# A change to a kernel

A Trainium2 kernel in raw Bass. Each change is traced through the code before it is run; then its result is given, and at the end why.

## The inputs

From the reference program:

~~~python
kernel_name = 'mk_seq_preln_d1_jaxref_r4_f49497'
_drawn_inputs = setup_inputs
def setup_inputs(seed: int=0):
    np.random.seed(seed)
    _w = jnp.asarray
    def _L0_attn_setup():
        import jax, jax.numpy as jnp
        import numpy as np
        D_MODEL = 512
        GN_EPS = 1e-05
        key = jax.random.key(seed)
        ks = jax.random.split(key, 6)
        B, T, D = (4, 512, D_MODEL)
        s = 1.0 / np.sqrt(D)
        return {'x': jax.random.normal(ks[0], (B, T, D), dtype=jnp.float32), 'Wr': jax.random.normal(ks[1], (D, D), dtype=jnp.float32) * s, 'Wk': jax.random.normal(ks[2], (D, D), dtype=jnp.float32) * s, 'Wv': jax.random.normal(ks[3], (D, D), dtype=jnp.float32) * s, 'Wo': jax.random.normal(ks[4], (D, D), dtype=jnp.float32) * s, 'decay': jnp.ones((D,), dtype=jnp.float32) * 0.99, 'gn_weight': jnp.ones((D,), dtype=jnp.float32), 'gn_bias': jnp.zeros((D,), dtype=jnp.float32)}
    _L0_attn_in = _L0_attn_setup()
    def _L0_ffn_setup():
        import jax, jax.numpy as jnp
        import numpy as np
        E = 64
        K = 4
        H = 512
        I = 384
        C = 64
        B, S = (1, 512)
        key = jax.random.key(seed)
        ks = jax.random.split(key, 8)
        sh = 1.0 / np.sqrt(H).astype(np.float32)
        si = 1.0 / np.sqrt(I).astype(np.float32)
        return {'x': jax.random.normal(ks[0], (B, S, H), jnp.float32), 'w_router': jax.random.normal(ks[1], (E, H), jnp.float32) * sh, 'w_gate': jax.random.normal(ks[2], (E, H, I), jnp.float32) * sh, 'w_up': jax.random.normal(ks[3], (E, H, I), jnp.float32) * sh, 'w_down': jax.random.normal(ks[4], (E, I, H), jnp.float32) * si, 'w_sh_gate': jax.random.normal(ks[5], (H, I), jnp.float32) * sh, 'w_sh_up': jax.random.normal(ks[6], (H, I), jnp.float32) * sh, 'w_sh_down': jax.random.normal(ks[7], (I, H), jnp.float32) * si}
    _L0_ffn_in = _L0_ffn_setup()
    _d = {'L0_attn_x': _L0_attn_in['x'], 'L0_attn_Wr': _L0_attn_in['Wr'], 'L0_attn_Wk': _L0_attn_in['Wk'], 'L0_attn_Wv': _L0_attn_in['Wv'], 'L0_attn_Wo': _L0_attn_in['Wo'], 'L0_attn_decay': _L0_attn_in['decay'], 'L0_attn_gn_weight': _L0_attn_in['gn_weight'], 'L0_attn_gn_bias': _L0_attn_in['gn_bias'], 'L0_ffn_w_router': _L0_ffn_in['w_router'], 'L0_ffn_w_gate': _L0_ffn_in['w_gate'], 'L0_ffn_w_up': _L0_ffn_in['w_up'], 'L0_ffn_w_down': _L0_ffn_in['w_down'], 'L0_ffn_w_sh_gate': _L0_ffn_in['w_sh_gate'], 'L0_ffn_w_sh_up': _L0_ffn_in['w_sh_up'], 'L0_ffn_w_sh_down': _L0_ffn_in['w_sh_down']}
    _x0 = _d['L0_attn_x']
    _d['L0_attn_x'] = jax.random.normal(jax.random.fold_in(jax.random.key(seed), 1), (2, 1024, 512), dtype=_x0.dtype)
    del _x0
    return _d
def setup_inputs(seed=0):
    import zlib
    import numpy as np
    out = dict(_drawn_inputs(seed))
    spreads = {'L0_attn_decay': (0.9900000095367432, 0.2),
     'L0_attn_gn_weight': (1.0, 0.2),
     'L0_attn_gn_bias': (0.0, 0.1)}
    factors = {}
    for name, (base, spread) in spreads.items():
        noise = np.random.default_rng([zlib.crc32(name.encode()), seed]).standard_normal(out[name].shape)
        drawn = base * np.exp(spread * noise) if base else spread * noise
        out[name] = jnp.asarray(drawn.astype(out[name].dtype))
    for name, factor in factors.items():
        out[name] = (out[name] * factor).astype(out[name].dtype)
    return out
~~~

## The kernel

This version passes the check below. Parts that the changes do not touch are left out, as marked.

~~~python
from contextlib import ExitStack
import concourse.bass as bass
from concourse import mybir
F32 = mybir.dt.float32
F32R = mybir.dt.float32r
U32 = mybir.dt.uint32
I32 = mybir.dt.int32
ALU = mybir.AluOpType
ACT = mybir.ActivationFunctionType
AX = mybir.AxisListType
P = 128
SEQS, T, D = 2, 1024, 512
TOKENS = SEQS * T
KC = D // P
TILES = T // P
HALF = 512
STEPS = KC * T // HALF
E, TOPK, I, C = 64, 4, 384, 64
IC = I // P
# ... lines 20 to 27 left out
ADD = 16
ADDS = 5 * ADD
def moe_block(nc, x, wr, wk, wv, wo, decay, gn_w, gn_b, w_router, w_gate, w_up, w_down,
# ... lines 31 to 33 left out
    with ExitStack() as ctx:
# ... lines 35 to 38 left out
        bank = [ctx.enter_context(nc.psum_tensor(f"bank{i}", [P, 512], F32)) for i in range(8)]
        ps_r, ps_k, ps_v, ps_t = bank[0:2], bank[2:4], bank[4:6], bank[6:8]
        ps_y, ps_l, ps_mean = [ps_r[0], ps_v[0], ps_r[1], ps_v[1]], ps_k, ps_k[1]
        ps_g, ps_u, ps_xt, ps_ht, ps_d = bank[0:2], bank[2:4], bank[4], bank[5], bank[6:8]
# ... lines 43 to 58 left out
        dec = tile("dec", [P, 5, KC])
# ... lines 60 to 65 left out
        w_hi, w_lo = ([tile(f"{n}_{part}", [P, KC, D], F32R, at=w_at[0] + (3 * side + i) * 2 * K4)
# ... lines 67 to 75 left out
        scale, inv = tile("scale", [P, KC, T], at=scale_at), tile("inv", [P, KC, T], at=inv_at)
        out_hi, out_lo = (tile(f"out_{n}", [P, KC, T], F32R, at=out_at + i * 4 * K4) for i, n in enumerate(("hi", "lo")))
        raw = [tile(f"{n}_raw", [P, KC, D], at=out_at + i * 2 * K4) for i, n in enumerate(("wr", "wv", "wk", "wo"))]
# ... lines 79 to 84 left out
        pos_i = tile("pos_i", [P, T], I32, at=st_at)
        xin_at, xn_at, xw_at = room(K4), room(K4), room(K4)
        xin = [tile(f"xin{u}", [P, D], at=xin_at + u * 2048) for u in range(2)]
        xn = [tile(f"xn{u}", [P, D], at=xn_at + u * 2048) for u in range(2)]
# ... lines 89 to 97 left out
        mv = [tile(f"mv{u}", [P, 2]) for u in range(4)]
        var_eps = [tile(f"var_eps{u}", [P, 1]) for u in range(4)]
        rstd = [tile(f"rstd{u}", [P, 1]) for u in range(4)]
# ... lines 101 to 125 left out
        xS = tile("xS", [P, KC, P])
        sg = [tile(f"sg{n}", [P, I]) for n in range(3)]
        gu = [tile(f"gu{n}", [P, I]) for n in range(3)]
# ... lines 129 to 131 left out
        yS = tile("yS", [P, D])
# ... lines 133 to 145 left out
        sh_gu = [sh_sb[:, w, :].rearrange("p (c n) -> p c n", c=KC) for w in range(2)]
# ... lines 147 to 149 left out
        def need(eng, s, v):
            if not isinstance(v, int) or v > 0:
                eng.wait_ge(s, v)
        dec_in, vectors_in = sem("dec_in"), sem("vectors_in")
        raw_in = [sem(f"raw_in{i}") for i in range(4)]
        router_in = sem("router_in")
        sh_full = sem("sh_full")
        ident_steps = sem("ident_steps")
        const_ready = sem("const_ready")
        setup = sem("setup")
        power_ready, inv_made = sem("power_ready"), sem("inv_made")
        hi_ready, lo_ready = sem("hi_ready"), sem("lo_ready")
# ... lines 162 to 164 left out
        var_ready, rstd_ready = sem("var_ready"), sem("rstd_ready")
        xn_ready = sem("xn_ready")
        xn_turned = sem("xn_turned")
# ... lines 168 to 195 left out
        xS_full = sem("xS_full")
        g_ready, u_ready, sg_ready, gu_ready, gu_turned, guT_ready, d_ready = (
            [sem(f"{n}{u}") for u in range(3)]
            for n in ("g_ready", "u_ready", "sg_ready", "gu_ready", "gu_turned", "guT_ready", "d_ready"))
        yA_ready, yB_ready, yS_ready = sem2("yA_ready"), sem2("yB_ready"), sem("yS_ready")
        added = sem("added")
        def xin_place(n):
            if n < TILES and n not in (4, 5):
                i = n % 6
                return ring[i], ring_full[i], 16 * (n // 6 + 1)
            return xin[n % 2], xin_full[n % 2], 16 * ((n - 4) // 2 + 1 - (n >= TILES))
        def xc_place(n):
# ... lines 208 to 213 stand in the diff
            def then(self, ins, apart=False):
                self.n += 1
                ins.then_inc(self.s, 1)
                self.eng.wait_ge(self.s, self.base + self.n)
                if apart:
                    self.eng.nop(nofuse=True)
# ... lines 220 to 223 left out
        def _(sp):
            def load_x(n, place):
                dst, full, _ = place(n)
                sp.dma_start(dst[:, :], x[n * P:(n + 1) * P, :]).then_inc(full, 16)
            def wait(s, v):
                need(sp, s, v)
                if not isinstance(v, int):
                    sp.nop(nofuse=True)
            def load_matrix(j, r, u, k):
                wait((g_ready, u_ready, d_ready)[k][1 - u], j - 1 + u)
                m = j * 6 + (u * 3 + k)
                for n in range(2 * PIECES):
# ... lines 236 to 241 left out
                    src = (w_gate, w_up, w_down)[k][bass.ds(j * 4 + (u * 2 + e), 1)].rearrange("a (p c) n -> (a p) (c n)", p=P)
                    sp.dma_start(slot(r, u)[:, e, k, cols], src[:, cols]).then_inc(w_full[n], 16)
            def load_shared_tile(j):
                wait(u_ready[2], j)
                sp.dma_start(xS[:, :, :].rearrange("p c t -> p (c t)"),
                             xt_dram[bass.ds(j, 1)].rearrange("a p n -> (a p) n")).then_inc(xS_full, 16)
            for n in range(2):
                load_x(n, xin_place)
            sp.dma_start(dec[:, 0, :], decay.rearrange("(p c) -> p c", c=KC)).then_inc(dec_in, 16)
            for n in range(2, 4):
# ... lines 252 to 262 stand in the diff
                load_x(n, xin_place)
            sp.wait_ge(xn_ready, TILES)
            for n in range(RING):
                load_x(n, xc_place)
            for n in range(RING, TILES):
                sp.wait_ge(xn_ready, TILES + n - RING + 1)
                load_x(TILES + n - 2, xin_place)
                sp.wait_ge(x2_stored[n % RING], 16)
                sp.wait_ge(xw_ready, n - RING + 1)
                load_x(n, xc_place)
            for n in range(2 * TILES - 2, 2 * TILES):
                sp.wait_ge(xn_ready, n - 1)
                load_x(n, xin_place)
# ... lines 276 to 283 left out
            for k, w in enumerate((sh_gate, sh_up, sh_down)):
                sp.dma_start(sh_sb[:, k, :], w.rearrange("(p c) n -> p (c n)", p=P)).then_inc(sh_full, 16)
            sp.wait_ge(y_ready, 2 * TILES)
            sp.wait_ge(logit_ready, 2 * TILES)
            for i in range(4):
                sp.wait_ge(xwT_stored[i], 16 * SEQS * TILES // 4)
            load_shared_tile(0)
# ... lines 291 to 299 stand in the diff
            with sp.Fori(0, (GROUPS - 4) // 3) as i:
                for n in range(3):
                    group(i * 3 + (n + 1), (n + 1) % 3)
# ... lines 303 to 305 left out
        def _(pool):
            seq = Steps(pool, pool_seq)
            pool.iota(pos_i[:, :], pattern=[[1, T]], base=0, channel_multiplier=0).then_inc(const_ready, 1)
# ... lines 309 to 313 left out
            norms = [0]
            def powers(count):
                for _ in range(count):
                    n = norms[0]
                    pool.wait_ge(var_ready, n + 1)
                    pool.tensor_tensor(rstd[n % 4][:, :], var_eps[n % 4][:, :], minus_half[:, :],
                                       ALU.pow).then_inc(rstd_ready, 1)
                    norms[0] += 1
# ... lines 322 to 333 stand in the diff
                t = slice(h * HALF, (h + 1) * HALF)
                pool.wait_ge(vcopy_done, s + 1)
                if b == 0:
                    pool.wait_ge(inv_ready, s + 1)
                pool.tensor_tensor(v_sb[u][:, :], v_sb[u][:, :], inv[:, c, t], ALU.mult).then_inc(vscaled, 1)
                pool.wait_ge(sig_done, s + 1)
                pool.tensor_tensor(r_sb[u][:, :], r_sb[u][:, :], scale[:, c, t], ALU.mult).then_inc(rscaled, 1)
            def out_low(s):
# ... lines 342 to 344 left out
                pool.tensor_tensor(out_lo[:, c, t], r_sb[u][:, :], out_hi[:, c, t].bitcast(F32),
                                   ALU.subtract).then_inc(outlo_done, 1)
            def add_row(n):
# ... lines 348 to 351 left out
                pool.tensor_tensor(x2[n][:, :], x2[n][:, :], row[:, :], ALU.add).then_inc(xrow_done, 1)
            def mask_weights(b):
                pool.wait_ge(exp_done, b + 1)
                pool.wait_ge(mask_ready, 2 * (b + 1))
                pool.tensor_tensor(wgt[:, :, :], wgt[:, :, :], mask[:, :, :], ALU.mult).then_inc(masked, 1)
            def scale_weights(b):
# ... lines 358 to 363 stand in the diff
                               wgt[:, :, :]).then_inc(wgt_stored, 16)
            for s in range(STEPS):
                scale_step(s)
                if s < 2:
                    powers(1)
                if s == 1:
                    pool.memset(logits[:, :, E:], SENTINEL)
                    pool.memset(pick8[:, :, TOPK:], SENTINEL)
                    pool.iota(ramp[:, :], pattern=[[-1, HALF]], base=TOKENS, channel_multiplier=0,
# ... lines 373 to 387 stand in the diff
                scale_step(s)
                if s > STEPS:
                    out_low(s - 1)
# ... lines 391 to 396 left out
            powers(1)
            add_row(TILES)
            add_row(TILES + 1)
            for n in range(TILES, 2 * TILES):
                powers(1)
# ... lines 402 to 406 left out
            def gather(j, u):
                need(pool, xg_turned[u], j)
                need(pool, wcol_ready[u], j)
                seq.then(pool.tensor_copy(gidx[u][:, :], pair_idx[:, bass.ds(j * 2 + u, 1)]), apart=True)
                pool.indirect_dma_start(out=xg[u][:, :], out_offset=None, in_=xw_dram[:, :],
# ... lines 412 to 424 stand in the diff
                        need(pool, added, j * ADDS + n * ADD)
                        pool.nop(nofuse=True)
                        pool.indirect_dma_start(out=out[:, :],
                                                out_offset=bass.IndirectOffsetOnAxis(ap=sidx[e][:, :], axis=0),
                                                in_=y[u][:, :], in_offset=None,
                                                compute_op=ALU.add).then_inc(added, ADD)
# ... lines 431 to 441 left out
            before = seq.n
            with pool.Fori(1, GROUPS - 1) as j:
                seq.loop(j - 1, 6, before)
# ... lines 445 to 447 left out
            seq.base, seq.n = 0, before + 6 * (GROUPS - 2)
            add_group(GROUPS - 1)
            pool.wait_ge(added, GROUPS * ADDS)
        @block.scalar
        def _(act):
            def turned_x(n):
                bank_n = n % 2 if n < TILES else 1
                act.wait_ge(xn_turned, n + 1)
                if n == TILES:
                    act.wait_ge(k_ready, STEPS)
                i = n % TILES
                act.activation(x_hi[:, :, i * P:(i + 1) * P], ps_t[bank_n][:, :].rearrange("p (c t) -> p c t", c=KC),
                               ACT.Copy).then_inc(xhi_ready, 1)
            def step(s):
                u = s % 2
                act.wait_ge(r_ready, s + 1)
                need(act, outlo_done, s - 1)
                need(act, stat_done, s - 1)
# ... lines 466 to 471 left out
                need(act, kv_done, s - 1)
# ... lines 473 to 476 left out
                act.activation(v_sb[u][:, :], ps_v[u][:, :], ACT.Copy).then_inc(vcopy_done, 1)
            def out_high(s):
                u, c, h = s % 2, s % KC, s % STEPS // KC
                act.wait_ge(out_done, s + 1)
                if s == 0:
                    act.wait_ge(lo_ready, 3)
                if s == STEPS:
                    act.wait_ge(y_ready, TILES)
                act.activation(out_hi[:, c, h * HALF:(h + 1) * HALF], r_sb[u][:, :], ACT.Copy).then_inc(outhi_done, 1)
            def turned_xw(n):
# ... lines 487 to 499 left out
                act.activation(xwT[n][:, :, :], ps_t[n % 2 if b else 0][:, :].rearrange("p (c t) -> p c t", c=KC),
                               ACT.Copy).then_inc(xwT_ready, 1)
                act.wait_ge(xwT_ready, n + 1)
                act.dma_start(xt_dram[n], xwT[n][:, :, :].rearrange("p c t -> p (c t)")).then_inc(xwT_stored[n % 4], 16)
            def exponentials(b):
                act.wait_ge(diff_ready, 2 * (b + 1))
# ... lines 506 to 522 stand in the diff
            act.wait_ge(rows_ready, 1)
            act.activation(row_w[:, :], ps_r[1][:, :], ACT.Copy).then_inc(rows_copied, 1)
            act.wait_ge(rows_ready, 2)
            act.activation(row_b[:, :], ps_v[1][:, :], ACT.Copy).then_inc(rows_copied, 1)
            act.wait_ge(vectors_in, 16 * 2)
            act.wait_ge(raw_in[3], 16)
            for c in range(KC):
                act.activation(wo_hi[:, c, :], raw[3][:, c, :], ACT.Copy, scale=gnw_sb[:, c:c + 1]).then_inc(wo_hi_ready, 1)
            for s in range(STEPS):
# ... lines 532 to 539 stand in the diff
                if i + 1 < TILES:
                    turned_x(TILES + 1 + i)
                turned_xw(i)
# ... lines 543 to 551 left out
            exponentials(1)
            def turned_tokens(j, u):
                act.wait_ge(xg_turned[u], j + 1)
# ... lines 555 to 582 stand in the diff
            with act.Fori(1, GROUPS - 1) as j:
                group(j)
            group(GROUPS - 1, last=True)
        @block.vector
        def _(dve):
            seq = Steps(dve, dve_seq)
            norms = [0, 0]
            def give_variance(var):
                dve.tensor_scalar(var_eps[norms[0] % 4][:, :], var, LN_EPS, None, ALU.add).then_inc(var_ready, 1)
                norms[0] += 1
            def take_power():
                norms[1] += 1
                dve.wait_ge(rstd_ready, norms[1])
                return rstd[(norms[1] - 1) % 4]
            def row_stats(src):
                u = norms[0] % 4
                seq.then(dve.bn_stats(stats[:, :], src[:, :]))
                seq.then(dve.bn_aggr(mv[u][:, :], stats[:, :]))
                give_variance(mv[u][:, 1:2])
            def normalise(src, dst):
                u = norms[1] % 4
                r = take_power()
                return dve.tensor_scalar(dst[:, :], src[:, :], mv[u][:, 0:1], r[:, :], ALU.subtract, ALU.mult)
            def x_stats(n):
                x_tile, full, value = xin_place(n)
                dve.wait_ge(full, value)
                row_stats(x_tile)
            def x_norm(n):
                need(dve, xn_turned, n - 1)
                normalise(xin_place(n)[0], xn[n % 2]).then_inc(xn_ready, 1)
            def x_low(n):
                bank_n = n % 2 if n < TILES else 1
                i = n % TILES
                dve.wait_ge(xhi_ready, n + 1)
                if n == TILES:
                    dve.wait_ge(k_ready, STEPS)
                for k in range(KC):
                    t = slice(i * P, (i + 1) * P)
                    ins = dve.tensor_tensor(x_lo[k][:, t], ps_t[bank_n][:, k * P:(k + 1) * P],
                                            x_hi[:, k, t].bitcast(F32), ALU.subtract)
                ins.then_inc(xlo_ready, 1)
            def invert(s):
                c, h = s % KC, s // KC
                t = slice(h * HALF, (h + 1) * HALF)
                dve.tensor_scalar(inv[:, c, t], inv[:, c, t], 1e10, None, ALU.min).then_inc(inv_ready, 1)
            def step(s):
# ... lines 629 to 631 left out
                dve.tensor_tensor(kv[:, :], ps_k[u][:, :], v_sb[u][:, :], ALU.mult).then_inc(kv_done, 1)
                dve.wait_ge(kv_done, s + 1)
                seq.then(dve.tensor_tensor_scan(state[u][:, :], ones[:, :].to_broadcast([P, HALF]), kv[:, :],
                                                0.0 if h == 0 else carry[:, c:c + 1], ALU.mult, ALU.add))
                if h == 0:
                    seq.then(dve.tensor_copy(carry[:, c:c + 1], state[u][:, HALF - 1:HALF]))
                dve.wait_ge(rscaled, s + 1)
                dve.tensor_tensor(r_sb[u][:, :], state[u][:, :], r_sb[u][:, :], ALU.mult).then_inc(out_done, 1)
                dve.wait_ge(out_done, s + 1)
                dve.bn_stats(gstats[:, s % STEPS, :], r_sb[u][:, :]).then_inc(stat_done, 1)
            def partition_mean(b):
                dve.wait_ge(stat_done, (b + 1) * STEPS)
                dve.nop(nofuse=True)
                dve.bn_aggr(gmv[:, :], gstats[:, :, :].rearrange("p a b -> p (a b)")).then_inc(gpart_ready, 1)
            def partition_variance(b):
                dve.wait_ge(gmean_ready, 2 * b + 1)
                dve.wait_ge(gpart_ready, 2 * b + 1)
                seq.then(dve.tensor_copy(gtmp[:, 0:1], ps_mean[:, 0:1]))
                seq.then(dve.tensor_tensor(gtmp[:, 1:2], gmv[:, 0:1], gtmp[:, 0:1], ALU.subtract))
                dve.scalar_tensor_tensor(out=gtmp[:, 2:3], in0=gtmp[:, 1:2], scalar=gtmp[:, 1:2], in1=gmv[:, 1:2],
                                         op0=ALU.mult, op1=ALU.add).then_inc(gpart_ready, 1)
# ... lines 653 to 655 left out
            def sequence_row(b):
# ... lines 657 to 661 left out
                dve.tensor_tensor(row[:, :], row_b[:, :], row[:, :], ALU.subtract).then_inc(row_ready, 1)
            def residual(n):
                dve.wait_ge(y_ready, n + 1)
                dve.wait_ge(xrow_done, n + 1)
                dve.scalar_tensor_tensor(out=x2[n][:, :], in0=ps_y[n % 4][:, :], scalar=grstd[:, :], in1=x2[n][:, :],
                                         op0=ALU.mult, op1=ALU.add).then_inc(x2_done, 1)
# ... lines 668 to 677 left out
            def pick(b, h):
                tiles = slice(h * TILES // 2, (h + 1) * TILES // 2)
                dve.wait_ge(logit_copied, b * TILES + tiles.stop)
                for i in range(tiles.start, tiles.stop):
                    dve.max(top8[:, i, :], logits[:, i, 0:E]).then_inc(dve_seq, 1)
                    seq.n += 1
                dve.wait_ge(dve_seq, seq.n)
                seq.then(dve.tensor_copy(pick8[:, tiles, 0:TOPK], top8[:, tiles, 0:TOPK]))
                dve.wait_ge(xn_turned, 2 * TILES)
                need(dve, wgt_stored, 16 * b)
                dve.tensor_tensor(wgt[:, tiles, :], logits[:, tiles, 0:E],
                                  top8[:, tiles, 0:1].to_broadcast([P, TILES // 2, E]), ALU.subtract).then_inc(diff_ready, 1)
                dve.wait_ge(diff_ready, 2 * b + h + 1)
                for i in range(tiles.start, tiles.stop):
                    dve.match_replace(logits[:, i, :], pick8[:, i, :], logits[:, i, :], TAKEN).then_inc(dve_seq, 1)
                    seq.n += 1
                dve.wait_ge(dve_seq, seq.n)
                dve.tensor_scalar(mask[:, tiles, :], logits[:, tiles, 0:E], TAKEN, None, ALU.is_equal).then_inc(mask_ready, 1)
                seq.then(dve.memset(logits[:, tiles, E:], SENTINEL))
            def make_keys(b):
                dve.wait_ge(mask_turned, 2 * (b + 1))
                dve.scalar_tensor_tensor(out=key[:, :], in0=ps_t[0][:, :], scalar=MEMBER, in1=ramp[:, :],
                                         op0=ALU.mult, op1=ALU.add).then_inc(keys_made, 1)
                dve.wait_ge(keys_made, b + 1)
            def best_rounds(b, rounds):
                for k in rounds:
                    found = best[:, 8 * k:8 * k + 8]
                    if k < C // 8 - 1:
                        seq.then(dve.max(found, key[:, :]))
                        seq.then(dve.match_replace(key[:, :], found, key[:, :], -1.0))
# ... lines 708 to 710 left out
            def weight_sums(b):
                dve.wait_ge(masked, b + 1)
                seq.then(dve.tensor_reduce(wsum[:, :, 0], wgt[:, :, :], AX.X, ALU.add))
                dve.reciprocal(wsum[:, :, :], wsum[:, :, :]).then_inc(sums_ready, 1)
            def gather_halves(b):
                seq.then(dve.tensor_scalar(cand[:, C:2 * C], best[0:E, :], -float(b * T), None, ALU.add))
                dve.wait_ge(best_moved, b + 1)
                seq.then(dve.tensor_scalar(cand[:, 2 * C:], ps_t[1][0:E, 0:C], -float(b * T), None, ALU.add))
            def merge_rounds(src, dst, rounds):
                for k in rounds:
                    found = dst[:, 8 * k:8 * k + 8]
                    seq.then(dve.max(found, src))
                    if k < C // 8 - 1:
                        seq.then(dve.match_replace(src, found, src, -1.0))
            dve.wait_ge(ident_steps, 1)
            x_stats(0)
            for n in range(1, 6):
                x_stats(n)
                x_norm(n - 1)
# ... lines 730 to 747 stand in the diff
                    invert(s + 1)
                if s in (1, 2):
                    for c in (2 * s - 2, 2 * s - 1):
                        dve.wait_ge(wo_hi_ready, c + 1)
                        dve.scalar_tensor_tensor(out=wo_lo[:, c, :], in0=raw[3][:, c, :], scalar=gnw_sb[:, c:c + 1],
# ... lines 753 to 776 stand in the diff
                    x_low(TILES + 1 + i)
                if i >= 1:
                    take_logits(i - 1)
            take_logits(TILES - 1)
            dve.wait_ge(const_ready, 3)
            seq.then(dve.tensor_scalar(ramp[E:P, :], ramp[E:P, :], -float(HALF), None, ALU.add))
# ... lines 783 to 800 left out
            partition_mean(1)
            partition_variance(1)
# ... lines 803 to 821 left out
            seq.then(dve.tensor_scalar(bump[:, :], slots[:, :], MEMBER, MEMBER, ALU.is_ge, ALU.mult))
            seq.then(dve.tensor_tensor(slots[:, :], slots[:, :], bump[:, :], ALU.subtract))
            for h in range(2):
                dve.tensor_scalar(tok2[:, h, :], slots[:, :], -1.0, float(TOKENS), ALU.mult, ALU.add).then_inc(tok_ready, 1)
            dve.wait_ge(tok_turned, 1)
# ... lines 827 to 838 stand in the diff
                    dve.tensor_copy(guT[n][:, :, :], src[:, 0:I].rearrange("p (c t) -> p c t", c=IC)).then_inc(guT_ready[n], 1)
# ... lines 840 to 846 stand in the diff
                    need(dve, yA_ready[u], j)
# ... lines 848 to 859 stand in the diff
            with dve.Fori(1, GROUPS) as j:
                group(j)
        @block.tensor
        def _(pe):
            def turn_x(n):
                pe.wait_ge(xn_ready, n + 1)
                need(pe, xlo_ready, n - 1 if n < TILES else n)
                bank_n = n % 2 if n < TILES else 1
                for c in range(KC):
                    ins = pe.transpose(ps_t[bank_n][:, c * P:(c + 1) * P], chunk(xn[n % 2][:, :], c), ident[:, :])
                ins.then_inc(xn_turned, 1)
            def output_rows():
                pe.wait_ge(vectors_in, 16 * 2)
                pe.wait_ge(raw_in[3], 16)
                for ps, vector in ((ps_r[1], gnw_sb), (ps_v[1], gnb_sb)):
                    for c in range(KC):
                        ins = pe.matmul(ps[:, :], vector[:, c:c + 1].to_broadcast([P, P]), raw[3][:, c, :],
                                        start=(c == 0), stop=(c == KC - 1))
                    ins.then_inc(rows_ready, 1)
            def step(s):
# ... lines 880 to 888 left out
                for i, (ps, free, ready) in enumerate(((ps_r, sig_done, r_ready), (ps_v, vcopy_done, v_ready),
                                                       (ps_k, kv_done, k_ready))):
                    if s == 0:
                        pe.wait_ge(lo_ready, i + 1)
                    need(pe, free, s - 1)
                    parts = []
                    for k in range(KC):
                        hi, lo = chunk(w_hi[i][:, k, :], c), chunk(w_lo[i][:, k, :], c)
                        parts += [(hi, x_hi[:, k, t]), (hi, x_lo[k][:, t]), (lo, x_hi[:, k, t])]
                    for n, (w, xp) in enumerate(parts):
                        ins = pe.matmul(ps[u][:, :], w, xp, start=(n == 0), stop=(n == len(parts) - 1))
                    ins.then_inc(ready, 1)
# ... lines 901 to 904 left out
            def project(n):
# ... lines 906 to 916 left out
                for m, (o, w) in enumerate(parts):
                    ins = pe.matmul(ps_y[n % 4][:, :], o, w, start=(m == 0), stop=(m == len(parts) - 1))
                ins.then_inc(y_ready, 1)
            def turn_xw(n):
# ... lines 921 to 929 left out
                for c in range(KC):
                    ins = pe.transpose(ps_t[bank_n][:, c * P:(c + 1) * P], chunk(xw[n][:, :], c), ident[:, :])
                ins.then_inc(xw_turned, 1)
            def router(n):
# ... lines 934 to 938 left out
                for c in range(KC):
                    ins = pe.matmul(ps_l[n % 2][:, 0:E], xwT[n][:, c, :], router_sb[:, c, :],
                                    start=(c == 0), stop=(c == KC - 1))
                ins.then_inc(logit_ready, 1)
            def turn_masks(b):
                pe.wait_ge(xlo_ready, 2 * TILES)
                pe.wait_ge(xwT_ready, (b + 1) * TILES)
                for h in range(2):
                    pe.wait_ge(mask_ready, 2 * b + h + 1)
                    for i in range(TILES // 2):
                        ins = pe.matmul(ps_t[0][h * E:(h + 1) * E, i * P:(i + 1) * P], mask[:, h * (TILES // 2) + i, :],
                                        ident[:, :], start=True, stop=True)
                    ins.then_inc(mask_turned, 1)
            def move_best(b):
                pe.wait_ge(best_ready, b + 1)
                pe.matmul(ps_t[1][0:E, 0:C], ident[:, E:P], best[:, :], start=True, stop=True).then_inc(best_moved, 1)
# ... lines 955 to 967 stand in the diff
                project(b * TILES)
# ... lines 969 to 974 stand in the diff
            pe.wait_ge(router_in, 16)
            for i in range(TILES):
                if i + 1 < TILES:
                    turn_x(TILES + 1 + i)
# ... lines 979 to 991 left out
            for i in range(TILES, 2 * TILES):
                if i + 4 < 2 * TILES:
                    project(i + 4)
                if i > TILES:
# ... lines 996 to 1007 stand in the diff
                    need(pe, guT_ready[2], j)
                else:
                    pe.wait_ge(xT_ready[0], j + 1)
                for c in range(KC):
                    ins = pe.transpose(ps_xt[:, c * P:(c + 1) * P], chunk(xg[u][:, 0:D], c), ident[:, :])
                ins.then_inc(xg_turned[u], 1)
            def group(j, r, last=False):
# ... lines 1015 to 1017 left out
                def gate_and_up(u):
                    pe.wait_ge(xT_ready[u], j + 1)
                    for w, (ps, ready) in enumerate(((ps_g[0], g_ready[u]), (ps_u[0], u_ready[u]))):
                        weights_in(j, u, w)
                        need(pe, (sg_ready, gu_ready)[w][1 - u], j + u)
                        for c in range(KC):
# ... lines 1024 to 1037 stand in the diff
                    if n == 0:
                        need(pe, guT_ready[1], j)
                    elif n == 1:
                        pe.wait_ge(guT_ready[0], j + 1)
                    else:
                        pe.wait_ge(xT_ready[1], j + 1)
                    for c in range(IC):
                        ins = pe.transpose(dst[:, c * P:(c + 1) * P], chunk(gu[n][:, :], c, IC), ident[:, :])
                    ins.then_inc(gu_turned[n], 1)
                def down_pair(u):
                    pe.wait_ge(guT_ready[u], j + 1)
                    weights_in(j, u, 2)
                    need(pe, yA_ready[1 - u], j + u)
                    need(pe, yB_ready[1 - u], j + u)
                    for c in range(IC):
                        for e in range(2):
                            ins = pe.matmul(ps_d[0][e * C:(e + 1) * C, :], guT[u][:, c, e * C:(e + 1) * C],
                                            down(r, u, e)[:, c, :], start=(c == 0), stop=(c == IC - 1))
                    ins.then_inc(d_ready[u], 1)
                def down_shared():
                    pe.wait_ge(guT_ready[2], j + 1)
                    need(pe, yS_ready, j)
                    for c in range(IC):
# ... lines 1061 to 1072 stand in the diff
                if not last:
                    turn_tokens(j + 1, 1)
                turn_gated(1, ps_ht)
# ... lines 1076 to 1109 left out
~~~

## The check

Each version is built for the chip and then run in the instruction-level simulator with its race detector on. The run must end, and the outputs must be finite and agree with the reference within bounds. A version can fail by a data race, a semaphore race, a deadlock, NaN or inf, wrong values, a read of memory that it has not written, or a refusal by the build. The simulator fills memory that was never written with NaN and refuses most reads of bytes that still belong to an earlier tile.

## Change 1, to the kernel above

~~~diff
--- before.py
+++ after.py
@@ -208,6 +208,8 @@
             i = n % RING if n < TILES else (n - TILES) // 2
             before = 2 if i < 2 else 1
             return x2[n], ring_full[i], 16 * (before + (n // RING if n < TILES else TILES // RING) + 1)
+        def turned_after(s):
+            return {0: (4,), 1: (5, 6), 2: (7,)}.get(s, ())
         class Steps:
             def __init__(self, eng, s):
                 self.eng, self.s, self.base, self.n = eng, s, 0, 0
@@ -252,11 +254,11 @@
                 load_x(n, xin_place)
             for i, w in enumerate((wr, wv, wk)):
                 sp.dma_start(raw[i][:, :, :], w.rearrange("(p c) n -> p c n", c=KC)).then_inc(raw_in[i], 16)
-            for n in range(4, 6):
-                load_x(n, xin_place)
             sp.dma_start(gnw_sb[:, :], gn_w.rearrange("(p c) -> p c", c=KC)).then_inc(vectors_in, 16)
             sp.dma_start(gnb_sb[:, :], gn_b.rearrange("(p c) -> p c", c=KC)).then_inc(vectors_in, 16)
             sp.dma_start(raw[3][:, :, :], wo.rearrange("(p c) n -> p c n", c=KC)).then_inc(raw_in[3], 16)
+            for n in range(4, 6):
+                load_x(n, xin_place)
             sp.dma_start(router_sb[:, :, :], w_router.rearrange("(p c) n -> p c n", c=KC)).then_inc(router_in, 16)
             for n in range(6, TILES + 2):
                 sp.wait_ge(xn_ready, n - 6 + 1 if n < TILES else n - TILES + 5)
@@ -291,9 +293,10 @@
             for k in range(3):
                 load_matrix(1, 1, 0, k)
             def group(j, r, last=False):
-                load_shared_tile(j)
                 for k in range(3):
                     load_matrix(j, r, 1, k)
+                    if k == 0:
+                        load_shared_tile(j)
                 if not last:
                     for k in range(3):
                         load_matrix(j + 1, (r + 1) % 3, 0, k)
@@ -322,12 +325,15 @@
             powers(1)
             pool.memset(mean_mat[:, :], 1.0 / P)
             pool.memset(ones[:, :], 1.0).then_inc(const_ready, 1)
+            powers(1)
             for i in range(3):
-                powers(1)
-                pool.wait_ge(hi_ready, i + 1)
-                pool.tensor_tensor(w_lo[i][:, :, :], raw[i][:, :, :], w_hi[i][:, :, :].bitcast(F32),
-                                   ALU.subtract).then_inc(lo_ready, 1)
-            powers(2)
+                for c in range(KC):
+                    if 2 * i + c in (0, 2, 4):
+                        powers(1)
+                    if c == 0:
+                        pool.wait_ge(hi_ready, i + 1)
+                    ins = pool.tensor_tensor(w_lo[i][:, c, :], raw[i][:, c, :], w_hi[i][:, c, :].bitcast(F32), ALU.subtract)
+                ins.then_inc(lo_ready, 1)
             def scale_step(s):
                 u, b, c = s % 2, s // STEPS, s % KC
                 h = s % STEPS // KC
@@ -358,6 +364,14 @@
                 pool.wait_ge(sums_ready, b + 1)
                 pool.tensor_tensor(wgt[:, :, :], wgt[:, :, :], wsum[:, :, :].to_broadcast([P, TILES, E]),
                                    ALU.mult).then_inc(wgt_ready, 1)
+            def norm_x(n):
+                mean = mv[norms[0] % 4]
+                powers(1)
+                r = rstd[(norms[0] - 1) % 4]
+                pool.wait_ge(rstd_ready, norms[0])
+                pool.wait_ge(xn_turned, n - 1)
+                pool.tensor_scalar(xn[n % 2][:, :], xin_place(n)[0][:, :], mean[:, 0:1], r[:, :],
+                                   ALU.subtract, ALU.mult).then_inc(xn_ready, 1)
             def store_weights(b):
                 pool.wait_ge(wgt_ready, b + 1)
                 pool.dma_start(xw_dram[b * T:(b + 1) * T, D:ROW].rearrange("(i p) e -> p i e", p=P),
@@ -373,15 +387,14 @@
                               allow_small_or_imprecise_dtypes=True).then_inc(const_ready, 1)
                 if s:
                     out_low(s - 1)
-            powers(1)
             out_low(STEPS - 1)
-            powers(1)
+            powers(2)
             add_row(0)
             add_row(1)
             for i in range(TILES):
                 powers(1)
                 if i + 1 < TILES:
-                    powers(1)
+                    norm_x(TILES + 1 + i)
                 if i + 2 < TILES:
                     add_row(i + 2)
             for s in range(STEPS, 2 * STEPS):
@@ -412,13 +425,13 @@
                                         in_offset=bass.IndirectOffsetOnAxis(ap=gidx[u][:, :], axis=0),
                                         ).then_inc(xg_full[u], 16)
             def add_group(j):
-                n = 0
+                pool.wait_ge(yS_ready, j + 1)
+                need(pool, added, j * ADDS)
+                if not isinstance(j, int):
+                    pool.nop(nofuse=True)
+                pool.dma_start(out[bass.ds(j * P, P), :], yS[:, :], accum_op=ALU.add).then_inc(added, ADD)
+                n = 1
                 for u in range(2):
-                    if u:
-                        pool.wait_ge(yS_ready, j + 1)
-                        pool.wait_ge(added, j * ADDS + n * ADD)
-                        pool.dma_start(out[bass.ds(j * P, P), :], yS[:, :], accum_op=ALU.add).then_inc(added, ADD)
-                        n += 1
                     for e, (y, ready) in enumerate(((yA, yA_ready), (yB, yB_ready))):
                         pool.wait_ge(ready[u], j + 1)
                         seq.then(pool.tensor_copy(sidx[e][:, :], idx[0:C, bass.ds(j * 4 + u * 2 + e, 1)]), apart=True)
@@ -506,17 +519,18 @@
                 act.activation(wgt[:, :, :], wgt[:, :, :], ACT.Exp).then_inc(exp_done, 1)
             act.wait_ge(dec_in, 16)
             act.activation(dec[:, 1, :], dec[:, 0, :], ACT.Sigmoid).then_inc(setup, 1)
-            act.wait_ge(setup, 2)
-            act.activation(dec[:, 3, :], dec[:, 2, :], ACT.Ln).then_inc(setup, 1)
+            for n in range(4):
+                turned_x(n)
+                if n == 1:
+                    act.wait_ge(setup, 2)
+                    act.activation(dec[:, 3, :], dec[:, 2, :], ACT.Ln).then_inc(setup, 1)
+                if n < 3:
+                    act.wait_ge(raw_in[n], 16)
+                    act.activation(w_hi[n][:, :, :], raw[n][:, :, :], ACT.Copy).then_inc(hi_ready, 1)
             act.wait_ge(setup, 3)
             act.wait_ge(const_ready, 1)
             for c in range(KC):
                 act.activation(scale[:, c, :], pos_i[:, :], ACT.Exp, scale=dec[:, 3, c:c + 1]).then_inc(setup, 1)
-            for n in range(4):
-                turned_x(n)
-                if n < 3:
-                    act.wait_ge(raw_in[n], 16)
-                    act.activation(w_hi[n][:, :, :], raw[n][:, :, :], ACT.Copy).then_inc(hi_ready, 1)
             for c in range(KC):
                 act.wait_ge(power_ready, c + 1)
                 act.activation(inv[:, c, :], inv[:, c, :], ACT.Exp).then_inc(inv_made, 1)
@@ -532,8 +546,8 @@
                 step(s)
                 if s:
                     out_high(s - 1)
-                if s < 4:
-                    turned_x(4 + s)
+                for n in turned_after(s):
+                    turned_x(n)
             out_high(STEPS - 1)
             turned_x(TILES)
             for i in range(TILES):
@@ -555,28 +569,30 @@
                 need(act, u_ready[u], j)
                 act.activation(xT[u][:, :, :], ps_xt[:, :].rearrange("p (c t) -> p c t", c=KC),
                                ACT.Copy).then_inc(xT_ready[u], 1)
+            def silu(j, n, u):
+                act.wait_ge(g_ready[n], j + 1)
+                need(act, gu_ready[n], j)
+                act.activation(sg[n][:, :], ps_g[u][:, 0:I], ACT.Silu).then_inc(sg_ready[n], 1)
             def group(j, last=False):
-                def silu(n, u):
-                    act.wait_ge(g_ready[n], j + 1)
-                    need(act, gu_ready[n], j)
-                    act.activation(sg[n][:, :], ps_g[u][:, 0:I], ACT.Silu).then_inc(sg_ready[n], 1)
                 def y_even(u):
                     act.wait_ge(d_ready[u], j + 1)
                     act.wait_ge(wcol_ready[u], j + 1)
-                    need(act, added, (j - 1) * ADDS + (3 * u + 1) * ADD)
+                    need(act, added, (j - 1) * ADDS + (2 * u + 2) * ADD)
                     act.activation(yA[u][:, :], ps_d[0][0:C, :], ACT.Copy, scale=wcol[u][0:C, :]).then_inc(yA_ready[u], 1)
-                silu(0, 0)
-                silu(2, 1)
+                if not isinstance(j, int) or j:
+                    silu(j, 2, 1)
+                silu(j, 0, 0)
+                act.wait_ge(d_ready[2], j + 1)
+                need(act, added, (j - 1) * ADDS + ADD)
+                act.activation(yS[:, :], ps_d[1][:, :], ACT.Copy).then_inc(yS_ready, 1)
                 y_even(0)
-                act.wait_ge(d_ready[2], j + 1)
-                need(act, added, (j - 1) * ADDS + 3 * ADD)
-                act.activation(yS[:, :], ps_d[1][:, :], ACT.Copy).then_inc(yS_ready, 1)
                 if not last:
                     turned_tokens(j + 1, 0)
-                silu(1, 0)
+                silu(j, 1, 0)
                 if not last:
                     turned_tokens(j + 1, 1)
                 y_even(1)
+            silu(0, 2, 1)
             for u in range(2):
                 turned_tokens(0, u)
             group(0)
@@ -730,18 +746,16 @@
                 if n == 1:
                     dve.wait_ge(setup, 1)
                     dve.tensor_scalar(dec[:, 2, :], dec[:, 1, :], 1e-7, None, ALU.max).then_inc(setup, 1)
-                if n == 2:
-                    dve.wait_ge(setup, 3)
-                    seq.then(dve.tensor_scalar(dec[:, 4, :], dec[:, 3, :], -1.0, None, ALU.mult))
-                if n in (3, 4):
-                    for c in (2 * n - 6, 2 * n - 5):
-                        dve.tensor_scalar(inv[:, c, :], pos_i[:, :], dec[:, 4, c:c + 1], 30.0,
-                                          ALU.mult, ALU.min).then_inc(power_ready, 1)
                 if n >= 2:
                     x_low(n - 2)
+            dve.wait_ge(setup, 3)
+            seq.then(dve.tensor_scalar(dec[:, 4, :], dec[:, 3, :], -1.0, None, ALU.mult))
+            for c in range(KC):
+                dve.tensor_scalar(inv[:, c, :], pos_i[:, :], dec[:, 4, c:c + 1], 30.0,
+                                  ALU.mult, ALU.min).then_inc(power_ready, 1)
+            x_norm(5)
             dve.wait_ge(inv_made, KC)
             invert(0)
-            x_norm(5)
             dve.wait_ge(const_ready, 2)
             for s in range(STEPS):
                 if s + 1 < STEPS:
@@ -753,24 +767,24 @@
                                                  in1=wo_hi[:, c, :].bitcast(F32), op0=ALU.mult,
                                                  op1=ALU.subtract).then_inc(wo_lo_ready, 1)
                 step(s)
-                if s < 4:
-                    x_low(4 + s)
+                for n in turned_after(s):
+                    x_low(n)
                 if s < 2:
                     x_stats(6 + s)
                     x_norm(6 + s)
+            partition_mean(0)
             x_stats(TILES)
-            partition_mean(0)
+            partition_variance(0)
             x_norm(TILES)
-            partition_variance(0)
-            x_low(TILES)
             sequence_variance(0)
             sequence_row(0)
+            x_low(TILES)
             residual(0)
             x_stats(TILES + 1)
             for i in range(TILES):
                 second_norm(i)
                 if i + 1 < TILES:
-                    x_norm(TILES + 1 + i)
+                    norms[1] += 1
                     residual(i + 1)
                     if i + 2 < TILES:
                         x_stats(TILES + 2 + i)
@@ -827,12 +841,12 @@
             dve.tensor_copy(idx[:, :], ps_g[0][:, 0:E]).then_inc(idx_ready, 1)
             dve.tensor_copy(pair_idx[0:C, :], chunk(ps_g[0][0:C, 0:E], 0, 2)).then_inc(idx_ready, 1)
             dve.tensor_copy(pair_idx[C:P, :], chunk(ps_g[0][C:P, 0:E], 1, 2)).then_inc(idx_ready, 1)
+            def gated(j, n, u):
+                dve.wait_ge(sg_ready[n], j + 1)
+                dve.wait_ge(u_ready[n], j + 1)
+                need(dve, gu_turned[n], j)
+                dve.tensor_tensor(gu[n][:, :], sg[n][:, :], ps_u[u][:, 0:I], ALU.mult).then_inc(gu_ready[n], 1)
             def group(j):
-                def gated(n, u):
-                    dve.wait_ge(sg_ready[n], j + 1)
-                    dve.wait_ge(u_ready[n], j + 1)
-                    need(dve, gu_turned[n], j)
-                    dve.tensor_tensor(gu[n][:, :], sg[n][:, :], ps_u[u][:, 0:I], ALU.mult).then_inc(gu_ready[n], 1)
                 def turn_copy(n, src):
                     dve.wait_ge(gu_turned[n], j + 1)
                     need(dve, d_ready[n], j)
@@ -840,7 +854,7 @@
                 def y_odd(u):
                     dve.wait_ge(d_ready[u], j + 1)
                     dve.wait_ge(wcol_ready[u], j + 1)
-                    need(dve, added, (j - 1) * ADDS + (3 * u + 2) * ADD)
+                    need(dve, added, (j - 1) * ADDS + (2 * u + 3) * ADD)
                     dve.tensor_scalar(yB[u][:, :], ps_d[0][C:P, :], wcol[u][C:P, :], None, ALU.mult).then_inc(yB_ready[u], 1)
                 for u in range(2):
                     dve.wait_ge(xg_full[u], 16 * (j + 1))
@@ -848,12 +862,12 @@
                     need(dve, yB_ready[u], j)
                     dve.tensor_copy(wcol[u][0:C, :], xg[u][0:C, bass.ds(j * 4 + (D + 2 * u), 1)])
                     dve.tensor_copy(wcol[u][C:P, :], xg[u][C:P, bass.ds(j * 4 + (D + 2 * u + 1), 1)]).then_inc(wcol_ready[u], 1)
-                gated(0, 0)
-                gated(2, 1)
+                gated(j, 2, 1)
+                gated(j, 0, 0)
+                turn_copy(2, ps_xt)
                 turn_copy(0, ps_ht)
-                turn_copy(2, ps_xt)
                 y_odd(0)
-                gated(1, 0)
+                gated(j, 1, 0)
                 turn_copy(1, ps_ht)
                 y_odd(1)
             group(0)
@@ -955,13 +969,11 @@
             pe.wait_ge(ident_steps, 2)
             for n in range(4):
                 turn_x(n)
-                if n == 2:
-                    output_rows()
+            output_rows()
             for s in range(STEPS):
                 step(s)
-                if s < 4:
-                    turn_x(4 + s)
-            turn_x(TILES)
+                for n in turned_after(s):
+                    turn_x(n)
             pe.wait_ge(wo_lo_ready, KC)
             pe.wait_ge(const_ready, 2)
             def first_projections(b):
@@ -969,6 +981,8 @@
                 project(b * TILES + 1)
                 average(b, 0)
                 average(b, 1)
+                if b == 0:
+                    turn_x(TILES)
                 project(b * TILES + 2)
                 project(b * TILES + 3)
             first_projections(0)
@@ -996,12 +1010,21 @@
                     router(i - 1)
                 turn_xw(i)
             router(2 * TILES - 1)
+            def shared_gate_and_up(j):
+                pe.wait_ge(xS_full, 16 * (j + 1))
+                for w, (ps, ready) in enumerate(((ps_g[1], g_ready[2]), (ps_u[1], u_ready[2]))):
+                    need(pe, (sg_ready, gu_ready)[w][2], j)
+                    for c in range(KC):
+                        ins = pe.matmul(ps[:, 0:I], xS[:, c, :], sh_gu[w][:, c, :],
+                                        start=(c == 0), stop=(c == KC - 1))
+                    ins.then_inc(ready, 1)
             turn_masks(1)
+            pe.wait_ge(sh_full, 16 * 3)
+            shared_gate_and_up(0)
             move_best(1)
             pe.wait_ge(tok_ready, 2)
             pe.transpose(ps_g[0][:, 0:E], tok2[:, :, :].rearrange("e a s -> e (a s)"), ident[0:E, 0:E]).then_inc(tok_turned, 1)
             pe.wait_ge(idx_ready, 3)
-            pe.wait_ge(sh_full, 16 * 3)
             def turn_tokens(j, u):
                 pe.wait_ge(xg_full[u], 16 * (j + 1))
                 if u == 0:
@@ -1024,14 +1047,6 @@
                             for e in range(2):
                                 ins = pe.matmul(ps[e * C:(e + 1) * C, 0:I], xT[u][:, c, e * C:(e + 1) * C],
                                                 gate_up(r, u, e, w)[:, c, :], start=(c == 0), stop=(c == KC - 1))
-                        ins.then_inc(ready, 1)
-                def shared_gate_and_up():
-                    pe.wait_ge(xS_full, 16 * (j + 1))
-                    for w, (ps, ready) in enumerate(((ps_g[1], g_ready[2]), (ps_u[1], u_ready[2]))):
-                        need(pe, (sg_ready, gu_ready)[w][2], j)
-                        for c in range(KC):
-                            ins = pe.matmul(ps[:, 0:I], xS[:, c, :], sh_gu[w][:, c, :],
-                                            start=(c == 0), stop=(c == KC - 1))
                         ins.then_inc(ready, 1)
                 def turn_gated(n, dst):
                     pe.wait_ge(gu_ready[n], j + 1)
@@ -1061,12 +1076,13 @@
                         ins = pe.matmul(ps_d[1][:, :], guT[2][:, c, :], sh_dn[:, c, :],
                                         start=(c == 0), stop=(c == IC - 1))
                     ins.then_inc(d_ready[2], 1)
+                if r or not isinstance(j, int) or j:
+                    shared_gate_and_up(j)
                 gate_and_up(0)
-                shared_gate_and_up()
+                turn_gated(2, ps_xt)
                 turn_gated(0, ps_ht)
-                turn_gated(2, ps_xt)
+                down_shared()
                 down_pair(0)
-                down_shared()
                 if not last:
                     turn_tokens(j + 1, 0)
                 gate_and_up(1)
~~~

### Trace

1. Hunks in order.
- `turned_after`: tiles turned after step s become {0:(4), 1:(5,6), 2:(7)}.
- SP: loads of x tiles 4, 5 (`xin`, `xin_full`) move behind `gnw_sb`, `gnb_sb`, `raw[3]`.
- SP `group`: `load_shared_tile(j)` moves behind `load_matrix(j, r, 1, 0)`.
- Pool setup: `w_lo` split per chunk, `powers` calls rearranged.
- Pool `norm_x`: new; reads `mv`, `rstd`, `xin`, writes `xn`, increments `xn_ready`.
- Pool loop: `powers(2)`, `norm_x(TILES + 1 + i)`.
- Pool `add_group`: the `yS` add becomes first on `added`.
- ACT setup: `Ln` inside the turn loop, the `scale` Exps after it; `turned_after`.
- ACT `group`: `silu(j, 2, 1)` first, hoisted for j=0; new `added` thresholds.
- DVE setup: `dec[:, 4]` and `inv` moved after the loop; tile 8 reordered; `x_norm` replaced by `norms[1] += 1`.
- DVE `group`: order 2 before 0, new thresholds.
- PE: `output_rows` after four turns; `turn_x(TILES)` inside `first_projections(0)`; `shared_gate_and_up` first, hoisted for j=0; `turn_gated(2, ps_xt)` and `down_shared` earlier.

2. Pool setup count. The condition is `2 * i + c in (0, 2, 4)`, with i in 0..2 and c in 0..3.
- i=0: values 0,1,2,3, hits at c=0 and c=2.
- i=1: values 2,3,4,5, hits at c=0 and c=2.
- i=2: values 4,5,6,7, a hit at c=0.

That is 5 calls. With the kept `powers(1)` and the added `powers(1)` the setup issues 7 powers, norms 0 to 6. The old code issued 1 + 3 + 2 = 6. DVE's count of six before the step loop agrees with the old figure: `x_stats(0)` and `x_stats(n)` for n in 1..5 give `var_ready` = 6.

3. Where the seventh sits. Order on Pool: norm 0, memsets, norm 1, norm 2 (i=0, c=0), norm 3 (i=0, c=2), `lo_ready` 1, norm 4, norm 5, `lo_ready` 2, then norm 6 at i=2, c=0. That call runs `pool.wait_ge(var_ready, n + 1)` with n=6, so it needs `var_ready` ≥ 7. It stands before the four `w_lo[2]` subtractions and so before `ins.then_inc(lo_ready, 1)` brings `lo_ready` to 3.

4. Who gives `var_ready` 7? Only `give_variance`, through `row_stats`. The seventh call is `x_stats(6 + s)` at s=0, placed on DVE after `step(0)` and `x_low(4)`. `step(0)` on DVE contains `dve.wait_ge(rscaled, s + 1)`. `rscaled` is incremented only in Pool's `scale_step(0)`, which Pool issues in `for s in range(STEPS)`, after the setup block. Cycle: Pool blocks at `var_ready` ≥ 7; DVE reaches `x_stats(6)` only after `rscaled` ≥ 1; Pool increments `rscaled` only after passing its wait. A second loop exists through PE: `pe.wait_ge(lo_ready, i + 1)` at s=0, i=2 needs 3, which stays at 2. Lines 629 to 631 are left out; the cycle rests on the printed `rscaled` wait. It holds on every schedule.

5. Is an earlier failure met before the hang? First, earlier waits in setup.
- DVE at n=1: `x_norm(0)`, then `setup` ≥ 1 (Sigmoid, needs only `dec_in`), then `setup` becomes 2.
- ACT: `turned_x(0)`, `hi_ready` 1, `turned_x(1)` needs `xn_turned` 2, which needs `x_norm(1)` and norm 1. Pool issues norm 1 before any `hi_ready` wait. Then `Ln` with `setup` ≥ 2 met, giving 3.
- Pool norm 2 needs `var_ready` 3, from `x_stats(2)`, which precedes `x_norm(1)` on DVE and is free.
- Norm 3 needs `hi_ready` 1 and `x_stats(3)`; DVE passes `x_low(0)` on `xhi_ready` 1.
- Norm 4 needs `x_stats(4)`, behind `x_norm(2)` and `x_low(1)`; both reachable. `hi_ready` 2 comes after `turned_x(1)`.
- Norm 5 needs `x_stats(5)`, behind `x_norm(3)` (`rstd_ready` 4) and `x_low(2)`; reachable.

So the run proceeds to norm 6 and stops there.

6. `setup` values. Increments: Sigmoid 1, DVE max 2, `Ln` 3, four Exps 4 to 7. The second is behind `wait_ge(setup, 1)`, the third behind `wait_ge(setup, 2)`, the Exps behind `act.wait_ge(setup, 3)`. Each of the values 1 to 3 has one producer, so `dve.wait_ge(setup, 3)` means `Ln` completed.

7. `pos_i` read on DVE. The moved `inv` writes read `pos_i`, written by Pool's `iota`. DVE has passed `take_power` waits on `rstd_ready`, incremented by later Pool instructions; the old placement at n=3, 4 leaned on the same chain, and the new one lies behind more such waits (`rstd_ready` 5). Lines 309 to 313 and 729 are left out. No printed line overwrites `pos_i` (at `st_at`) before DVE's `step(0)`, which follows on the same engine behind `inv_made`.

8. `rstd` and `var_eps` rings of 4. Norm 4 writes `rstd[0]` after `var_ready` 5; `x_stats(4)` follows `x_norm(0)` on DVE with `seq.then` waits between. Norm 5 writes `rstd[1]` after `x_stats(5)`, which follows `x_norm(1)`. The slot rule for `rstd` is tied to `var_ready`, and that wait closes it.

9. `w_lo[i][:, c, :]`. Chunks are disjoint; reads of `w_hi[i]` follow `pool.wait_ge(hi_ready, i + 1)` at c=0, and `hi_ready` follows `act.wait_ge(raw_in[n], 16)`. Only the last chunk increments `lo_ready`; its reader, PE `step(0)`, is ordered to the earlier chunks through Pool's queue, each core handling its own partitions. Operands are SBUF only, legal for GpSimd.

10. `output_rows` after `turn_x(3)`: waits `vectors_in` 32 and `raw_in[3]` 16, both issued on SP without waits and now earlier. It writes `ps_r[1]`, `ps_v[1]`, read by ACT behind `rows_ready`. PE `step(0)` writes `ps_r[0]`, `ps_v[0]`, other banks, then blocks at `lo_ready` 3. ACT `step(0)` writes `r_sb`, `v_sb` and later blocks on step 1. Tiles 4, 5 have their own `xin_full[0]`, `xin_full[1]` at 16.

11. Build. `pool.tensor_scalar` in `norm_x` uses SBUF operands and two fp32 `[P, 1]` scalars; the Trainium skill does not say that GpSimd refuses this. `need(pool, added, j * ADDS)` handles an int or a register j. `if not isinstance(j, int) or j` short-circuits for register j. No new tiles; one helper, no new semaphores.

12. Places past the hang, briefly. `added` order becomes yS, yA0, yB0, yA1, yB1 at 16, 32, 48, 64, 80: `yS` waits +16, `y_even` (2u+2)·16 = 32, 64, `y_odd` (2u+3)·16 = 48, 80, all matching. `xn_ready` passes from DVE to Pool at tile 9. The extra power would also shift `norms[0]` by one, so `mv[norms[0] % 4]` in `norm_x` would name the wrong slot. None of this executes.

13. Weighing. The cycle of steps 3 and 4 is certain on every schedule and is met before the first step finishes. Steps 5 to 10 show no race on printed lines before it; a build refusal of the Pool `tensor_scalar` is possible but unsupported. The expected result is a deadlock, Pool at `var_ready` ≥ 7 and DVE inside `step(0)`.

Verdict before the run: it deadlocks (chance of passing: 2 in 100).

### Result

The version deadlocked.

~~~text
DeadlockException: Deadlock detected!
simulate(): machine quiescent with 37 timeline(s) still parked — deadlock:
  core 0 I-1013: parked on SemWait { wait: SyncWait { sync_type: semaphore, id: 125, ant_name: Some("var_ready"), wait_mode: sem_ge_imm, wait_value: Some(7), wait_reg: None }, receive_overhead_ns: 35 }
  core 0 I-1563: parked on SemWait { wait: SyncWait { sync_type: semaphore, id: 128, ant_name: Some("xn_turned"), wait_mode: sem_ge_imm, wait_value: Some(5), wait_reg: None }, receive_overhead_ns: 8 }
  core 0 I-203: parked on SemWait { wait: SyncWait { sync_type: semaphore, id: 127, ant_name: Some("xn_ready"), wait_mode: sem_ge_imm, wait_value: Some(8), wait_reg: None }, receive_overhead_ns: 0 }
  core 0 I-2067: parked on SemWait { wait: SyncWait { sync_type: semaphore, id: 133, ant_name: Some("k_ready"), wait_mode: sem_ge_imm, wait_value: Some(1), wait_reg: None }, receive_overhead_ns: 11 }
[cut]
~~~

## Trying a fix

Steps 2 to 4 found it: the message's `var_ready` wait for 7 is Pool's seventh setup power, at i=2, c=0. The list is cut before DVE's `rscaled` wait. Dropping that call leaves six and keeps the first four loop placements.

~~~diff
--- before.py
+++ after.py
@@ -329,5 +329,5 @@
             for i in range(3):
                 for c in range(KC):
-                    if 2 * i + c in (0, 2, 4):
+                    if i < 2 and c % 2 == 0:
                         powers(1)
                     if c == 0:
~~~

The loop now issues four powers, at c=0 and c=2 of i=0 and i=1, so setup ends at norm 5 and `lo_ready` can reach 3. Norms 6 and 7 follow `scale_step(0)` and `scale_step(1)`. The count also puts tile 9 at norm 11 in `norm_x`, if the left-out `residual` lines give a variance. New risks are faults the deadlock hid: the handover of `xn_ready` and bank reuse by `shared_gate_and_up(0)`. The printed waits appear to cover them. Chance of passing: 77 in 100.

The patched version passed the check.

The run confirms that six setup powers end the deadlock and that no later fault fails the check; it was not run on a chip. The patch cures the fault: it drops only the (2,0) call, adds no wait and gives up no printed overlap. "The list is cut before DVE's `rscaled` wait" is doubtful: I-2067's `k_ready` wait is likely DVE's and comes first. That tile 9's variance is the one norm 11 waits for rests on left-out lines: those for `residual`, as the forecast says, and those of `sequence_variance`. No hunk was tested alone.

## Why change 1 failed

The rule comes from the code: each `powers` call blocks Pool at `pool.wait_ge(var_ready, n + 1)`, so Pool's setup may issue only as many as DVE has variances before its step loop. That is six, `x_stats(0)` to `x_stats(5)`. The original setup kept to it with 1 + 3 + 2 calls.

In the run the cycle likely closed through PE. Its `pe.wait_ge(lo_ready, i + 1)` holds back the `ps_k` matmuls of the first step, so DVE, likely in left-out lines of `step(0)`, does not get as far as `dve.wait_ge(rscaled, s + 1)`. The waits on `xn_turned` (likely ACT's `turned_x(4)`) and `xn_ready` (likely SP) are downstream.

A chip would hang too (not run): the Trainium skill, Debugging Trainium Hangs, names unsatisfiable semaphore waits as a cause of hangs.

The trace in hindsight. Steps 2 to 4 decided the case. Step 4 closed the cycle through `rscaled`; the parked wait is on `k_ready`, likely DVE in left-out lines, so the "second loop" through PE is likely the one met.

Step 10 is false in "later blocks on step 1": `turned_x(4)` comes first and waits for `xn_turned` 5. Step 11's "one helper" is two, `turned_after` and `norm_x`. Step 7 is false in listing line 729 as left out: it is the printed `x_norm(n - 1)`.

Steps 7 and 10 leaned on left-out lines. The deadlocked run already settles step 11's doubt: the build accepts Pool's `tensor_scalar`. Step 12's `norms[0]` shift comes from the extra call, so the patched version lacks it.

To carry over. When a change rewrites the condition that places calls which wait on a counted semaphore, enumerate its hits over every loop index. Compare the total with the increments the producing engine can make before it waits on work that this engine issues only after those calls.
